# Self-attention pipeline over eight batches: new placement of side jobs, low-weight work re-split between Pool and Vector, spread semaphores split in two, and softmax sums freed in halves

A Trainium2 kernel in raw Bass, reviewed for correctness before it was run.

## The reference

~~~python
import numpy as np
import jax
import jax.numpy as jnp
def _softmax(x, axis=-1):
    return jax.nn.softmax(x, axis=axis)
def _gelu(x):
    return jax.nn.gelu(x, approximate=True)
def _silu(x):
    return jax.nn.silu(x)
def _sigmoid(x):
    return jax.nn.sigmoid(x)
def _layernorm(x, axis=-1, eps=1e-05):
    m = jnp.mean(x, axis=axis, keepdims=True)
    v = jnp.var(x, axis=axis, keepdims=True)
    return (x - m) / jnp.sqrt(v + eps)
def _scatter_add(tgt, idx, src, axis=0):
    return tgt.at[idx].add(src)
def _segment_sum(src, seg, n):
    return jax.ops.segment_sum(src, seg, n)
kernel_name = 'mk_conv_seq_d1_conv_nchw256_r2_e01132'
def setup_inputs(seed: int=0):
    np.random.seed(seed)
    _w = jnp.asarray
    def _rec_inputs():
        import jax
        import jax.numpy as jnp
        _gk = jax.random.key(seed)
        x = 7.22e-05 + 1 * jax.random.normal(jax.random.fold_in(_gk, 1), (8, 128, 32, 32), jnp.float32)
        return x
    x = _rec_inputs()
    def _L0_conv_setup():
        import jax, jax.numpy as jnp
        import numpy as np
        B, C, CI, H, W = (8, 128, 64, 32, 32)
        key = jax.random.key(seed)
        ks = jax.random.split(key, 8)
        s = 0.05
        return {'x': jax.random.normal(ks[0], (B, C, H, W), dtype=jnp.float32), 'Wq': jax.random.normal(ks[1], (CI, C), dtype=jnp.float32) * s, 'bq': jax.random.normal(ks[2], (CI,), dtype=jnp.float32) * s, 'Wk': jax.random.normal(ks[3], (CI, C), dtype=jnp.float32) * s, 'bk': jax.random.normal(ks[4], (CI,), dtype=jnp.float32) * s, 'Wv': jax.random.normal(ks[5], (C, C), dtype=jnp.float32) * s, 'bv': jax.random.normal(ks[6], (C,), dtype=jnp.float32) * s, 'gamma': jnp.zeros((1,), dtype=jnp.float32) + 0.5}
    _L0_conv_all = _L0_conv_setup()
    _L0_conv_in = {k: v for k, v in _L0_conv_all.items() if k in ('Wq', 'bq', 'Wk', 'bk', 'Wv', 'bv', 'gamma')}
    del _L0_conv_all
    return {'x': x, 'L0_conv_Wq': _L0_conv_in['Wq'], 'L0_conv_bq': _L0_conv_in['bq'], 'L0_conv_Wk': _L0_conv_in['Wk'], 'L0_conv_bk': _L0_conv_in['bk'], 'L0_conv_Wv': _L0_conv_in['Wv'], 'L0_conv_bv': _L0_conv_in['bv'], 'L0_conv_gamma': _L0_conv_in['gamma']}
def reference(x, L0_conv_Wq, L0_conv_bq, L0_conv_Wk, L0_conv_bk, L0_conv_Wv, L0_conv_bv, L0_conv_gamma):
    import jax
    import jax.numpy as jnp
    def _L0_conv_ref(x, Wq, bq, Wk, bk, Wv, bv, gamma):
        import jax, jax.numpy as jnp
        import numpy as np
        B, C, CI, H, W = (8, 128, 64, 32, 32)
        b, c, h, w = x.shape
        n = h * w
        xf = x.reshape(b, c, n)
        q = jnp.einsum('oc,bcn->bon', Wq, xf) + bq[None, :, None]
        k = jnp.einsum('oc,bcn->bon', Wk, xf) + bk[None, :, None]
        v = jnp.einsum('oc,bcn->bon', Wv, xf) + bv[None, :, None]
        attn = jnp.einsum('bci,bcj->bij', q, k)
        attn = jax.nn.softmax(attn, axis=-1)
        out = jnp.einsum('bcn,bmn->bcm', v, attn).reshape(b, c, h, w)
        return gamma * out + x
    def _gn(v, G=32, eps=1e-05):
        B_, C_, H_, W_ = v.shape
        g = v.reshape(B_, G, C_ // G, H_, W_)
        m = jnp.mean(g, axis=(2, 3, 4), keepdims=True)
        s = jnp.var(g, axis=(2, 3, 4), keepdims=True)
        return ((g - m) / jnp.sqrt(s + eps)).reshape(v.shape)
    def _ln_c(v, eps=1e-06):
        m = jnp.mean(v, axis=1, keepdims=True)
        s = jnp.var(v, axis=1, keepdims=True)
        return (v - m) / jnp.sqrt(s + eps)
    def _ln_t(v, eps=1e-05):
        m = jnp.mean(v, axis=-1, keepdims=True)
        s = jnp.var(v, axis=-1, keepdims=True)
        return (v - m) / jnp.sqrt(s + eps)
    def _to_tokens(v):
        B_, C_, H_, W_ = v.shape
        return v.reshape(B_, C_, H_ * W_).transpose(0, 2, 1)
    def _from_tokens(t, like):
        B_, C_, H_, W_ = like.shape
        return t.transpose(0, 2, 1).reshape(B_, C_, H_, W_)
    x = _L0_conv_ref(x, L0_conv_Wq, L0_conv_bq, L0_conv_Wk, L0_conv_bk, L0_conv_Wv, L0_conv_bv, L0_conv_gamma)
    return x
_drawn_inputs = setup_inputs
def setup_inputs(seed=0):
    import zlib
    import numpy as np
    out = dict(_drawn_inputs(seed))
    spreads = {}
    factors = {'L0_conv_bq': 4.162, 'L0_conv_bk': 8.0}
    for name, (base, spread) in spreads.items():
        noise = np.random.default_rng([zlib.crc32(name.encode()), seed]).standard_normal(out[name].shape)
        drawn = base * np.exp(spread * noise) if base else spread * noise
        out[name] = jnp.asarray(drawn.astype(out[name].dtype))
    for name, factor in factors.items():
        out[name] = (out[name] * factor).astype(out[name].dtype)
    return out
~~~

## The kernel before

This version passed the check below.

~~~python
from collections import namedtuple
from contextlib import ExitStack
import concourse.bass as bass
import concourse.mybir as mybir
BATCHES = 8
CHANNELS = 128
HEAD = 64
PIXELS = 32 * 32
TILE = 128
CHUNK = 512
CHUNKS = PIXELS // CHUNK
TILES = PIXELS // TILE
CHUNK_TILES = CHUNK // TILE
STEPS = CHUNKS * TILES
AHEAD = 2
RING = 4
VCOLS = 2 * CHANNELS + 2
MASK_ROWS = 2
IDENTITY_MADE = 2
SETUP_MADE = 14
WEIGHT_LOADS = 7
JOBS = {
    0: ["v0_next"],
    1: ["mx4a", "mx4b"],
    2: ["mx5a", "mx5b"],
    3: ["mx6a", "mx6b"],
    4: ["mx7a", "mx7b"],
    5: ["mt1", "qk_next"],
    7: ["out_prev"],
    8: ["v1_next"],
    9: ["mx0a_next", "mx0b_next"],
    10: ["mx1a_next", "mx1b_next"],
    11: ["mx2a_next", "mx2b_next"],
    12: ["mx3a_next", "mx3b_next"],
    13: ["mt0_next"],
    14: ["out_this"],
}
PROLOGUE_JOBS = ["qk_next", "v0_next", "v1_next", "mx0a_next", "mx0b_next", "mx1a_next", "mx1b_next",
                 "mx2a_next", "mx2b_next", "mx3a_next", "mx3b_next", "mt0_next"]
BANKS = {"qk": (0, 1), "v0": (0,), "v1": (0,), "mt0": (0,), "mt1": (0,), "out": (1,)}
def banks_of(job):
    return ("ab".index(job[3]),) if job.startswith("mx") else BANKS[job.split("_")[0]]
def bank_order(bank, jobs):
    return [j for j in jobs if bank in banks_of(j)]
Batch = namedtuple("Batch", "pair parity")
def index(b):
    return 2 * b.pair + b.parity
def after(b):
    return Batch(b.pair, 1) if b.parity == 0 else Batch(b.pair + 1, 0)
def before(b):
    return Batch(b.pair, 0) if b.parity == 1 else Batch(b.pair - 1, 1)
def over_batches(engine, batch_body):
    batch_body(Batch(0, 0), False, True)
    with engine.Fori(0, BATCHES // 2 - 1) as pair:
        batch_body(Batch(pair, 1), True, True)
        batch_body(Batch(pair + 1, 0), True, True)
    batch_body(Batch(BATCHES // 2 - 1, 1), True, False)
def on_pool(k):
    return k % RING == RING - 1
def lo_count(b, k):
    if on_pool(k):
        return STEPS // RING * index(b) + k // RING + 1
    return (STEPS - STEPS // RING) * index(b) + (RING - 1) * (k // RING) + k % RING + 1
def mx_count(b, job):
    return 2 * TILES * index(b) + 2 * int(job[2]) + "ab".index(job[3]) + 1
def jobs_of(step, has_prev, has_next):
    return [j for j in JOBS.get(step, []) if (has_prev or j != "out_prev") and (has_next or not j.endswith("_next"))]
def wait(engine, semaphore, count):
    if isinstance(count, int) and count <= 0:
        return
    engine.wait_ge(semaphore, count)
def job_before(bank, job, b, has_prev, has_next):
    prologue = bank_order(bank, PROLOGUE_JOBS)
    if b is None:
        i = prologue.index(job)
        return (prologue[i - 1], None) if i else (None, None)
    order = bank_order(bank, [j for s in range(STEPS) for j in jobs_of(s, has_prev, has_next)])
    i = order.index(job)
    if i:
        return order[i - 1], b
    if not has_prev:
        return prologue[-1], None
    return bank_order(bank, [j for s in range(STEPS) for j in JOBS.get(s, [])])[-1], before(b)
def attention_program(nc, x, Wq, bq, Wk, bk, Wv, bv, gamma, out):
    fp32 = mybir.dt.float32
    fp32r = mybir.dt.float32r
    bf16 = mybir.dt.bfloat16
    ALU = mybir.AluOpType
    ACT = mybir.ActivationFunctionType
    AX = mybir.AxisListType
    x_dram = x.rearrange("b c h w -> b c (h w)")
    out_dram = out.rearrange("b c h w -> b c (h w)")
    with ExitStack() as ctx:
        def sbuf(name, shape, dtype):
            return ctx.enter_context(nc.sbuf_tensor(name, shape, dtype))
        def psum(name, shape, dtype):
            return ctx.enter_context(nc.psum_tensor(name, shape, dtype))
        def sem(name):
            return ctx.enter_context(nc.semaphore(name))
        identity = sbuf("identity", [128, 128], fp32)
        identity_r = sbuf("identity_r", [128, 128], fp32r)
        w_qk = sbuf("w_qk", [2 * HEAD, CHANNELS], fp32)
        w_v = sbuf("w_v", [CHANNELS, CHANNELS], fp32)
        w_qk_t = sbuf("w_qk_t", [CHANNELS, 2 * HEAD], fp32)
        w_v_t = sbuf("w_v_t", [CHANNELS, CHANNELS], fp32)
        b_qk = sbuf("b_qk", [2 * HEAD, 1], fp32)
        b_v = sbuf("b_v", [CHANNELS, 1], fp32)
        gamma_col = sbuf("gamma_col", [128, 1], fp32)
        gamma_bv = sbuf("gamma_bv", [128, 1], fp32)
        x_sb = sbuf("x_sb", [CHANNELS, 2, PIXELS], fp32)
        x_bias = sbuf("x_bias", [CHANNELS, 2, PIXELS], fp32)
        v_full = sbuf("v_full", [TILE, 2, CHUNK_TILES, CHANNELS], fp32)
        qk_hi = sbuf("qk_hi", [2 * HEAD, PIXELS], fp32r)
        qk_lo = sbuf("qk_lo", [2 * HEAD, PIXELS], fp32r)
        q_hihi = [sbuf(f"q_hihi{p}", [128, PIXELS], fp32r) for p in range(2)]
        k_hilo = [sbuf(f"k_hilo{p}", [128, PIXELS], fp32r) for p in range(2)]
        q_lomax = [sbuf(f"q_lomax{p}", [128, PIXELS], fp32r) for p in range(2)]
        k_hione = [sbuf(f"k_hione{p}", [128, PIXELS], fp32r) for p in range(2)]
        values = [sbuf(f"values{p}", [TILE, TILES, VCOLS], fp32r) for p in range(2)]
        values_b = [sbuf(f"values_b{p}", [TILE, TILES, CHANNELS + 2], bf16) for p in range(2)]
        neg_max = sbuf("neg_max", [TILE, 2, TILES], fp32)
        neg_max_all = sbuf("neg_max_all", [TILE, TILES], fp32)
        neg_max_split = sbuf("neg_max_split", [TILE, 2, TILES], fp32r)
        weight = sbuf("weight", [TILE, RING, CHUNK], fp32)
        weight_hi = sbuf("weight_hi", [TILE, RING, CHUNK], fp32r)
        weight_lo = sbuf("weight_lo", [TILE, RING, CHUNK], bf16)
        low_sum = sbuf("low_sum", [TILE, CHUNK_TILES, CHANNELS], fp32)
        total = sbuf("total", [TILE, CHUNK_TILES, CHANNELS], fp32)
        one_over = sbuf("one_over", [TILE, CHUNK_TILES], fp32)
        scaled = sbuf("scaled", [TILE, CHUNK_TILES, CHANNELS], fp32)
        y_sb = sbuf("y_sb", [CHANNELS, CHUNKS, CHUNK], fp32)
        scores = psum("scores", [TILE, 2, CHUNK], fp32)
        sums = psum("sums", [TILE, CHUNK_TILES, CHUNK], fp32)
        work = psum("work", [128, 2 * CHUNK], fp32)
        weights_loaded = sem("weights_loaded")
        x_loaded = [sem(f"x_loaded{p}") for p in range(2)]
        spread_loaded = [sem(f"spread_loaded{p}") for p in range(2)]
        y_stored = [sem(f"y_stored{h}") for h in range(CHUNKS)]
        pool_setup = sem("pool_setup")
        x_bias_done = sem("x_bias_done")
        v_hi_done = sem("v_hi_done")
        v_lo_done = sem("v_lo_done")
        values_b_done = sem("values_b_done")
        weight_lo_pool_done = sem("weight_lo_pool_done")
        scaled_done = sem("scaled_done")
        w_turned = sem("w_turned")
        qk_done = sem("qk_done")
        v_done = sem("v_done")
        mx_done = sem("mx_done")
        mt_done = sem("mt_done")
        scores_done = sem("scores_done")
        sums_step = sem("sums_step")
        sums_done = sem("sums_done")
        out_turned = sem("out_turned")
        qk_hi_done = sem("qk_hi_done")
        v_full_done = sem("v_full_done")
        weight_hi_done = sem("weight_hi_done")
        low_sum_done = sem("low_sum_done")
        max_rows_done = sem("max_rows_done")
        w_ready = sem("w_ready")
        qk_lo_done = sem("qk_lo_done")
        neg_max_done = sem("neg_max_done")
        neg_max_all_done = sem("neg_max_all_done")
        neg_max_hi_done = sem("neg_max_hi_done")
        neg_max_split_done = sem("neg_max_split_done")
        weight_lo_done = sem("weight_lo_done")
        sums_freed = sem("sums_freed")
        y_done = sem("y_done")
        block = ctx.enter_context(nc.Block())
        def bank(i):
            return work[:, i * CHUNK:(i + 1) * CHUNK]
        def chunk(h):
            return slice(h * CHUNK, (h + 1) * CHUNK)
        def tile(t):
            return slice(t * TILE, (t + 1) * TILE)
        @block.sync
        def _(sp):
            def image(dram, b):
                n = index(b)
                return dram[n] if isinstance(n, int) else dram[bass.ds(sp.snap(n), 1)].rearrange("b c n -> (b c) n")
            def x_of(b):
                return image(x_dram, b)
            def load_x(b, source):
                sp.dma_start(x_sb[:, b.parity], source).then_inc(x_loaded[b.parity], 16)
            def spread(b):
                p, done = b.parity, spread_loaded[b.parity]
                sp.wait_ge(qk_hi_done, CHUNKS * index(b) + CHUNKS)
                sp.dma_start(q_hihi[p][0:HEAD, :].bitcast(fp32), qk_hi[0:HEAD, :].bitcast(fp32)).then_inc(done, 16)
                sp.dma_start(k_hilo[p][0:HEAD, :].bitcast(fp32), qk_hi[HEAD:2 * HEAD, :].bitcast(fp32)).then_inc(done, 16)
                sp.dma_start(q_hihi[p][HEAD:2 * HEAD, :].bitcast(fp32), qk_hi[0:HEAD, :].bitcast(fp32)).then_inc(done, 16)
                sp.dma_start(k_hione[p][0:HEAD, :].bitcast(fp32), qk_hi[HEAD:2 * HEAD, :].bitcast(fp32)).then_inc(done, 16)
                sp.wait_ge(qk_lo_done, CHUNKS * index(b) + CHUNKS)
                sp.dma_start(k_hilo[p][HEAD:2 * HEAD, :].bitcast(fp32), qk_lo[HEAD:2 * HEAD, :].bitcast(fp32)).then_inc(done, 16)
                sp.dma_start(q_lomax[p][0:HEAD, :].bitcast(fp32), qk_lo[0:HEAD, :].bitcast(fp32)).then_inc(done, 16)
            def store_y(b, h):
                place = image(out_dram, b)
                sp.wait_ge(y_done, CHUNKS * index(b) + h + 1)
                sp.dma_start(place[:, chunk(h)], y_sb[:, h]).then_inc(y_stored[h], 16)
            def batch(b, has_prev, has_next, load):
                if load:
                    source = x_of(after(after(b)))
                    sp.wait_ge(v_lo_done, CHUNKS * index(b) + CHUNKS)
                    load_x(after(after(b)), source)
                if has_next:
                    spread(after(b))
                if has_prev:
                    store_y(before(b), 1)
                store_y(b, 0)
            load_x(Batch(0, 0), x_of(Batch(0, 0)))
            sp.dma_start(b_qk[0:HEAD, :], bq.rearrange("(p a) -> p a", a=1)).then_inc(weights_loaded, 16)
            sp.dma_start(b_qk[HEAD:2 * HEAD, :], bk.rearrange("(p a) -> p a", a=1)).then_inc(weights_loaded, 16)
            sp.dma_start(b_v[:, :], bv.rearrange("(p a) -> p a", a=1)).then_inc(weights_loaded, 16)
            sp.dma_start(gamma_col[:, :], gamma.rearrange("(p a) -> p a", a=1).broadcast_to([128, 1])).then_inc(weights_loaded, 16)
            load_x(Batch(0, 1), x_of(Batch(0, 1)))
            spread(Batch(0, 0))
            batch(Batch(0, 0), False, True, True)
            with sp.Fori(0, BATCHES // 2 - 2) as pair:
                batch(Batch(pair, 1), True, True, True)
                batch(Batch(pair + 1, 0), True, True, True)
            batch(Batch(2, 1), True, True, True)
            batch(Batch(3, 0), True, True, False)
            batch(Batch(3, 1), True, False, False)
            store_y(Batch(3, 1), 1)
            for h in range(CHUNKS):
                sp.wait_ge(y_stored[h], 16 * BATCHES)
        @block.gpsimd
        def _(pool):
            pool.memset(identity[:, :], 0.0).then_inc(pool_setup, 1)
            pool.wait_ge(pool_setup, 1)
            pool.affine_select(out=identity[:, :], in_=identity[:, :], compare_op=ALU.not_equal, fill=1.0,
                               base=0, pattern=[[-1, 128]], channel_multiplier=1).then_inc(pool_setup, 1)
            pool.wait_ge(pool_setup, IDENTITY_MADE)
            pool.tensor_scalar(identity_r[:, :], identity[:, :], 0.0, 1.0, ALU.add, ALU.mult).then_inc(pool_setup, 1)
            made = IDENTITY_MADE + 1
            for p in range(2):
                pool.wait_ge(pool_setup, made)
                pool.memset(values[p][:, :, 2 * CHANNELS:VCOLS].bitcast(fp32), 1.0).then_inc(pool_setup, 1)
                pool.memset(values_b[p][:, :, CHANNELS:CHANNELS + 2], 1.0).then_inc(pool_setup, 1)
                pool.wait_ge(pool_setup, made + 2)
                pool.memset(q_lomax[p][HEAD:128, :].bitcast(fp32), 0.0).then_inc(pool_setup, 1)
                pool.memset(k_hione[p][HEAD:128, :].bitcast(fp32), 0.0).then_inc(pool_setup, 1)
                pool.wait_ge(pool_setup, made + 4)
                pool.memset(k_hione[p][HEAD:HEAD + MASK_ROWS, :].bitcast(fp32), 1.0).then_inc(pool_setup, 1)
                made += 5
            pool.wait_ge(pool_setup, made)
            pool.wait_ge(weights_loaded, 16 * WEIGHT_LOADS)
            pool.tensor_scalar(gamma_bv[:, :], b_v[:, :], gamma_col[:, :], 1.0, ALU.mult, ALU.mult).then_inc(pool_setup, 1)
            pool.wait_ge(pool_setup, SETUP_MADE)
            def add_bias(b):
                pool.wait_ge(x_loaded[b.parity], 16 * b.pair + 16)
                wait(pool, y_done, CHUNKS * (index(b) - 1))
                pool.tensor_scalar(x_bias[:, b.parity], x_sb[:, b.parity], gamma_bv[:, :], 1.0,
                                   ALU.add, ALU.mult).then_inc(x_bias_done, 1)
            def split_values(b, half):
                tiles = slice(half * CHUNK_TILES, (half + 1) * CHUNK_TILES)
                c = CHUNKS * index(b) + half
                pool.wait_ge(v_full_done, c + 1)
                wait(pool, sums_step, STEPS * (index(b) - 1))
                pool.tensor_scalar(values[b.parity][:, tiles, CHANNELS:2 * CHANNELS], v_full[:, half], 0.0, 1.0,
                                   ALU.add, ALU.mult).then_inc(v_hi_done, 1)
                pool.tensor_scalar(values_b[b.parity][:, tiles, 0:CHANNELS], v_full[:, half], 0.0, 1.0,
                                   ALU.add, ALU.mult).then_inc(values_b_done, 1)
                pool.wait_ge(v_hi_done, c + 1)
                pool.tensor_tensor(values[b.parity][:, tiles, 0:CHANNELS], v_full[:, half],
                                   values[b.parity][:, tiles, CHANNELS:2 * CHANNELS], ALU.subtract).then_inc(v_lo_done, 1)
            def low_weights(b, k):
                g, r = STEPS * index(b) + k, k % RING
                pool.wait_ge(weight_hi_done, g + 1)
                wait(pool, sums_step, g - RING + 1)
                pool.tensor_tensor(weight_lo[:, r], weight[:, r], weight_hi[:, r], ALU.subtract).then_inc(weight_lo_pool_done, 1)
            def scale(b, h):
                pool.wait_ge(sums_freed, CHUNKS * index(b) + h + 1)
                wait(pool, out_turned, CHUNKS * index(b) + h)
                for it in range(CHUNK_TILES):
                    last = pool.tensor_scalar(scaled[:, it], total[:, it], one_over[:, it:it + 1], gamma_col[:, :],
                                              ALU.mult, ALU.mult)
                last.then_inc(scaled_done, 1)
            def batch(b, has_prev, has_next):
                for k in range(STEPS):
                    if k == 0 and has_next:
                        split_values(after(b), 0)
                    if k == 2 and has_prev:
                        scale(before(b), 1)
                    if k == 7 and has_next:
                        add_bias(after(b))
                    if k == 8 and has_next:
                        split_values(after(b), 1)
                    if k == 10:
                        scale(b, 0)
                    if k + 1 < STEPS and on_pool(k + 1):
                        low_weights(b, k + 1)
            add_bias(Batch(0, 0))
            for half in range(CHUNKS):
                split_values(Batch(0, 0), half)
            for n in range(BATCHES):
                batch(Batch(n // 2, n % 2), n > 0, n < BATCHES - 1)
            scale(Batch(BATCHES // 2 - 1, 1), 1)
        @block.tensor
        def _(pe):
            pe.wait_ge(pool_setup, IDENTITY_MADE)
            pe.wait_ge(weights_loaded, 16 * WEIGHT_LOADS)
            pe.transpose(bank(0)[:, 0:128], w_qk[:, :], identity[:, :]).then_inc(w_turned, 1)
            pe.transpose(bank(1)[:, 0:128], w_v[:, :], identity[:, :]).then_inc(w_turned, 1)
            pe.wait_ge(w_ready, 2)
            def wait_read_out(bank_used, job, b):
                n = Batch(0, 0) if b is None else after(b)
                if job is None:
                    pe.wait_ge(w_ready, 2)
                elif job == "qk_next":
                    pe.wait_ge(qk_lo_done, CHUNKS * index(n) + bank_used + 1)
                elif job in ("v0_next", "v1_next"):
                    pe.wait_ge(v_full_done, CHUNKS * index(n) + int(job[1]) + 1)
                elif job.startswith("mx"):
                    pe.wait_ge(neg_max_done, mx_count(n if job.endswith("_next") else b, job))
                elif job.startswith("mt"):
                    pe.wait_ge(max_rows_done, CHUNKS * index(n if job.endswith("_next") else b) + int(job[2]) + 1)
                elif job == "out_prev":
                    pe.wait_ge(y_done, CHUNKS * index(b))
                elif job == "out_this":
                    pe.wait_ge(y_done, CHUNKS * index(b) + 1)
            def take_bank(i, job, b, flags):
                wait_read_out(i, *job_before(i, job, b, *flags))
            def project_qk(n, takes):
                pe.wait_ge(x_loaded[n.parity], 16 * n.pair + 16)
                for h in range(CHUNKS):
                    take_bank(h, "qk_next", *takes)
                    pe.matmul(bank(h), w_qk_t[:, :], x_sb[:, n.parity, chunk(h)], start=True, stop=True).then_inc(qk_done, 1)
            def project_v(n, half, takes):
                pe.wait_ge(x_loaded[n.parity], 16 * n.pair + 16)
                take_bank(0, f"v{half}_next", *takes)
                for t in range(CHUNK_TILES):
                    last = pe.matmul(bank(0)[:, tile(t)], x_sb[:, n.parity, tile(half * CHUNK_TILES + t)], w_v_t[:, :],
                                     start=True, stop=True)
                last.then_inc(v_done, 1)
            def max_scores(n, job, takes):
                p, t, h = n.parity, int(job[2]), "ab".index(job[3])
                pe.wait_ge(spread_loaded[p], 96 * n.pair + 96)
                take_bank(h, job, *takes)
                pe.matmul(bank(h), q_hihi[p][:, tile(t)], k_hilo[p][:, chunk(h)], start=True, stop=True).then_inc(mx_done, 1)
            def turn_max(n, h, job, takes):
                pe.wait_ge(neg_max_split_done, CHUNKS * index(n) + h + 1)
                take_bank(0, job, *takes)
                for t in range(CHUNK_TILES):
                    last = pe.transpose(bank(0)[0:2, tile(t)].bitcast(fp32r), neg_max_split[:, :, h * CHUNK_TILES + t],
                                        identity_r[:, :])
                last.then_inc(mt_done, 1)
            def turn_out(n, h, job, takes):
                pe.wait_ge(scaled_done, CHUNKS * index(n) + h + 1)
                take_bank(1, job, *takes)
                for it in range(CHUNK_TILES):
                    last = pe.transpose(bank(1)[:, tile(it)], scaled[:, it], identity[:, :])
                last.then_inc(out_turned, 1)
            def do_job(job, b, n, takes):
                if job == "qk_next":
                    project_qk(n, takes)
                elif job in ("v0_next", "v1_next"):
                    project_v(n, int(job[1]), takes)
                elif job.startswith("mx"):
                    max_scores(n if job.endswith("_next") else b, job, takes)
                elif job.startswith("mt"):
                    turn_max(n if job.endswith("_next") else b, int(job[2]), job, takes)
                elif job == "out_prev":
                    turn_out(before(b), 1, job, takes)
                elif job == "out_this":
                    turn_out(b, 0, job, takes)
            def score_tile(b, k):
                h, j, p = k // TILES, k % TILES, b.parity
                if k % TILES == 0:
                    pe.wait_ge(max_rows_done, CHUNKS * index(b) + h + 1)
                wait(pe, weight_hi_done, STEPS * index(b) + k - 1)
                pe.matmul(scores[:, k % 2], k_hilo[p][:, tile(j)], q_hihi[p][:, chunk(h)], start=True, stop=False)
                pe.matmul(scores[:, k % 2], k_hione[p][:, tile(j)], q_lomax[p][:, chunk(h)],
                          start=False, stop=True).then_inc(scores_done, 1)
            def weighted_sums(b, k):
                h, j, p, r = k // TILES, k % TILES, b.parity, k % RING
                g = STEPS * index(b) + k
                if j % CHUNK_TILES == 0 and h == 0:
                    half = j // CHUNK_TILES
                    pe.wait_ge(v_lo_done, CHUNKS * index(b) + half + 1)
                    pe.wait_ge(values_b_done, CHUNKS * index(b) + half + 1)
                pe.wait_ge(weight_hi_done, g + 1)
                if j == 0:
                    wait(pe, sums_freed, CHUNKS * index(b) + h)
                def hi(stop):
                    for it in range(CHUNK_TILES):
                        last = pe.matmul(sums[:, it, 0:VCOLS], weight_hi[:, r, tile(it)], values[p][:, j],
                                         start=(j == 0), stop=stop)
                    return last
                def lo():
                    pe.wait_ge(weight_lo_pool_done if on_pool(k) else weight_lo_done, lo_count(b, k))
                    for it in range(CHUNK_TILES):
                        last = pe.matmul(sums[:, it, CHANNELS:VCOLS], weight_lo[:, r, tile(it)], values_b[p][:, j],
                                         start=False, stop=False)
                    return last
                if j < TILES - 1:
                    hi(False)
                    lo().then_inc(sums_step, 1)
                else:
                    lo().then_inc(sums_step, 1)
                    hi(True).then_inc(sums_done, 1)
            for job in PROLOGUE_JOBS:
                if job == "mt0_next":
                    pe.wait_ge(pool_setup, SETUP_MADE)
                do_job(job, None, Batch(0, 0), (None, (False, False)))
            for k in range(AHEAD):
                score_tile(Batch(0, 0), k)
            def batch(b, has_prev, has_next):
                for k in range(STEPS):
                    if k + AHEAD < STEPS:
                        score_tile(b, k + AHEAD)
                    elif has_next:
                        score_tile(after(b), k + AHEAD - STEPS)
                    for job in jobs_of(k, has_prev, has_next):
                        do_job(job, b, after(b), (b, (has_prev, has_next)))
                    weighted_sums(b, k)
            over_batches(pe, batch)
            last_batch = Batch(BATCHES // 2 - 1, 1)
            pe.wait_ge(scaled_done, CHUNKS * BATCHES)
            wait_read_out(1, "out_this", last_batch)
            for it in range(CHUNK_TILES):
                last = pe.transpose(bank(1)[:, tile(it)], scaled[:, it], identity[:, :])
            last.then_inc(out_turned, 1)
        @block.scalar
        def _(act):
            act.dma_start(w_qk[0:HEAD, :], Wq).then_inc(weights_loaded, 16)
            act.dma_start(w_qk[HEAD:2 * HEAD, :], Wk).then_inc(weights_loaded, 16)
            act.dma_start(w_v[:, :], Wv).then_inc(weights_loaded, 16)
            act.wait_ge(weights_loaded, 16 * WEIGHT_LOADS)
            def round_qk(n):
                for h in range(CHUNKS):
                    act.wait_ge(qk_done, CHUNKS * index(n) + h + 1)
                    if h == 0:
                        m = before(n)
                        if not isinstance(index(n), int) or index(n) > 0:
                            act.wait_ge(spread_loaded[m.parity], 96 * m.pair + 96)
                    act.activation(qk_hi[:, chunk(h)], bank(h), ACT.Identity, bias=b_qk[:, :]).then_inc(qk_hi_done, 1)
            def take_v(n, half):
                c = CHUNKS * index(n) + half
                act.wait_ge(v_done, c + 1)
                wait(act, v_lo_done, c - 1)
                act.activation(v_full[:, half], bank(0).rearrange("p (t c) -> p t c", c=CHANNELS),
                               ACT.Copy).then_inc(v_full_done, 1)
            def write_max_rows(n, h):
                act.wait_ge(mt_done, CHUNKS * index(n) + h + 1)
                done = act.activation(q_lomax[n.parity][HEAD:HEAD + MASK_ROWS, chunk(h)], bank(0)[0:2, :], ACT.Copy)
                done.then_inc(max_rows_done, 1)
            def do_job(job, b, n):
                if job == "qk_next":
                    round_qk(n)
                elif job in ("v0_next", "v1_next"):
                    take_v(n, int(job[1]))
                elif job.startswith("mt"):
                    write_max_rows(n if job.endswith("_next") else b, int(job[2]))
            def exponentials(b, k):
                g, r = STEPS * index(b) + k, k % RING
                act.wait_ge(scores_done, g + 1)
                if k >= RING:
                    act.wait_ge(weight_lo_pool_done if on_pool(k) else weight_lo_done, lo_count(b, k - RING))
                elif not isinstance(index(b), int) or index(b) > 0:
                    act.wait_ge(weight_lo_pool_done if on_pool(k) else weight_lo_done, lo_count(before(b), k - RING + STEPS))
                act.activation(weight[:, r], scores[:, k % 2], ACT.Exp)
                wait(act, sums_step, g - RING + 1)
                act.activation(weight_hi[:, r], scores[:, k % 2], ACT.Exp).then_inc(weight_hi_done, 1)
            def take_low_sum(b, h):
                c = CHUNKS * index(b) + h
                act.wait_ge(sums_done, c + 1)
                wait(act, sums_freed, c)
                act.activation(low_sum[:, :, :], sums[:, :, 0:CHANNELS], ACT.Copy).then_inc(low_sum_done, 1)
            for job in PROLOGUE_JOBS:
                if job == "mt0_next":
                    act.wait_ge(pool_setup, SETUP_MADE)
                do_job(job, None, Batch(0, 0))
            for k in range(AHEAD):
                exponentials(Batch(0, 0), k)
            def batch(b, has_prev, has_next):
                for k in range(STEPS):
                    if k == 0 and has_prev:
                        take_low_sum(before(b), 1)
                    if k == TILES:
                        take_low_sum(b, 0)
                    if k + AHEAD < STEPS:
                        exponentials(b, k + AHEAD)
                    elif has_next:
                        exponentials(after(b), k + AHEAD - STEPS)
                    for job in jobs_of(k, has_prev, has_next):
                        do_job(job, b, after(b))
            over_batches(act, batch)
            take_low_sum(Batch(BATCHES // 2 - 1, 1), 1)
        @block.vector
        def _(dve):
            for i, w in enumerate((w_qk_t, w_v_t)):
                dve.wait_ge(w_turned, i + 1)
                done = dve.tensor_copy(w[:, :], bank(i)[:, 0:128])
                done.then_inc(w_ready, 1)
            dve.wait_ge(weights_loaded, 16 * WEIGHT_LOADS)
            def rest_of_qk(n):
                for h in range(CHUNKS):
                    dve.wait_ge(qk_hi_done, CHUNKS * index(n) + h + 1)
                    done = dve.scalar_tensor_tensor(qk_lo[:, chunk(h)], bank(h), b_qk[:, :], qk_hi[:, chunk(h)],
                                                    ALU.add, ALU.subtract)
                    done.then_inc(qk_lo_done, 1)
            def maximum(n, job):
                t, h = int(job[2]), "ab".index(job[3])
                dve.wait_ge(mx_done, mx_count(n, job))
                dve.reduce_max(neg_max[:, h, t:t + 1], bank(h), AX.X, negate=True).then_inc(neg_max_done, 1)
                if t % CHUNK_TILES == CHUNK_TILES - 1 and h == 1:
                    c = CHUNKS * index(n) + t // CHUNK_TILES
                    cols = slice(t + 1 - CHUNK_TILES, t + 1)
                    dve.wait_ge(neg_max_done, mx_count(n, job))
                    dve.tensor_tensor(neg_max_all[:, cols], neg_max[:, 0, cols], neg_max[:, 1, cols],
                                      ALU.min).then_inc(neg_max_all_done, 1)
                    dve.wait_ge(neg_max_all_done, c + 1)
                    wait(dve, mt_done, c - 1)
                    dve.tensor_copy(neg_max_split[:, 0, cols], neg_max_all[:, cols]).then_inc(neg_max_hi_done, 1)
                    dve.wait_ge(neg_max_hi_done, c + 1)
                    dve.tensor_tensor(neg_max_split[:, 1, cols], neg_max_all[:, cols], neg_max_split[:, 0, cols],
                                      ALU.subtract).then_inc(neg_max_split_done, 1)
            def finish(n, h):
                c = CHUNKS * index(n) + h
                dve.wait_ge(out_turned, c + 1)
                dve.wait_ge(x_bias_done, index(n) + 1)
                wait(dve, y_stored[h], 16 * index(n))
                done = dve.tensor_tensor(y_sb[:, h], bank(1), x_bias[:, n.parity, chunk(h)], ALU.add)
                done.then_inc(y_done, 1)
            def do_job(job, b, n):
                if job == "qk_next":
                    rest_of_qk(n)
                elif job.startswith("mx"):
                    maximum(n if job.endswith("_next") else b, job)
                elif job == "out_prev":
                    finish(before(b), 1)
                elif job == "out_this":
                    finish(b, 0)
            def low_weights(b, k):
                g, r = STEPS * index(b) + k, k % RING
                dve.wait_ge(weight_hi_done, g + 1)
                wait(dve, sums_step, g - RING + 1)
                dve.tensor_tensor(weight_lo[:, r], weight[:, r], weight_hi[:, r], ALU.subtract).then_inc(weight_lo_done, 1)
            def add_sums(b, h):
                c = CHUNKS * index(b) + h
                dve.wait_ge(low_sum_done, c + 1)
                wait(dve, scaled_done, c)
                dve.reciprocal(one_over[:, :], sums[:, :, 2 * CHANNELS])
                dve.tensor_tensor(total[:, :, :], sums[:, :, CHANNELS:2 * CHANNELS], low_sum[:, :, :],
                                  ALU.add).then_inc(sums_freed, 1)
            for job in PROLOGUE_JOBS:
                do_job(job, None, Batch(0, 0))
            low_weights(Batch(0, 0), 0)
            def batch(b, has_prev, has_next):
                for k in range(STEPS):
                    if k == 0 and has_prev:
                        add_sums(before(b), 1)
                    if k == TILES:
                        add_sums(b, 0)
                    if k + 1 < STEPS:
                        if not on_pool(k + 1):
                            low_weights(b, k + 1)
                    elif has_next:
                        low_weights(after(b), 0)
                    for job in jobs_of(k, has_prev, has_next):
                        do_job(job, b, after(b))
            over_batches(dve, batch)
            last_batch = Batch(BATCHES // 2 - 1, 1)
            add_sums(last_batch, 1)
            finish(last_batch, 1)
_INS = ["x", "L0_conv_Wq", "L0_conv_bq", "L0_conv_Wk", "L0_conv_bk", "L0_conv_Wv", "L0_conv_bv", "L0_conv_gamma"]
_OUT = (BATCHES, CHANNELS, 32, 32)
def kernel(**inputs):
    import numpy as np
    import concourse.bacc as bacc
    from concourse.bass_utils import run_bass_kernel_spmd
    nc = bacc.Bacc("TRN2", target_bir_lowering=False, num_devices=1)
    arrays, args = {}, []
    for name in _INS:
        a = np.ascontiguousarray(inputs[name])
        arrays[f"in_{name}"] = a
        args.append(nc.dram_tensor(f"in_{name}", a.shape, mybir.dt.from_np(a.dtype), kind="ExternalInput").ap())
    args.append(nc.dram_tensor("out_0", _OUT, mybir.dt.float32, kind="ExternalOutput").ap())
    attention_program(nc, *args)
    result = run_bass_kernel_spmd(nc, [arrays], core_ids=[0])
    return result.results[0]["out_0"]
~~~

## The change

The change tightens the steady-state schedule. Side jobs may now sit before or after a step's weighted sums, and the Pool engine takes steps 1, 4, 9 and 12 of the low-weight subtraction. The spread copies signal two semaphores, so the max-score matmuls need not wait for operands that only the score tiles use. The four accumulator banks are finished, drained and freed two at a time, so the next chunk's sums can begin while the second half of the previous chunk is still being read.

~~~diff
--- before.py
+++ after.py
@@ -12,32 +12,38 @@
 TILES = PIXELS // TILE
 CHUNK_TILES = CHUNK // TILE
 STEPS = CHUNKS * TILES
 AHEAD = 2
+HALVES = 2
+HALF_TILES = CHUNK_TILES // HALVES
 RING = 4
 VCOLS = 2 * CHANNELS + 2
 MASK_ROWS = 2
 IDENTITY_MADE = 2
 SETUP_MADE = 14
 WEIGHT_LOADS = 7
 JOBS = {
-    0: ["v0_next"],
-    1: ["mx4a", "mx4b"],
-    2: ["mx5a", "mx5b"],
-    3: ["mx6a", "mx6b"],
-    4: ["mx7a", "mx7b"],
-    5: ["mt1", "qk_next"],
-    7: ["out_prev"],
-    8: ["v1_next"],
-    9: ["mx0a_next", "mx0b_next"],
-    10: ["mx1a_next", "mx1b_next"],
-    11: ["mx2a_next", "mx2b_next"],
-    12: ["mx3a_next", "mx3b_next"],
-    13: ["mt0_next"],
-    14: ["out_this"],
+    0: (["mx4a", "mx4b"], []),
+    1: (["mx5a"], ["mx5b"]),
+    2: (["mx6a"], ["mx6b"]),
+    3: (["mx7a", "mx7b"], []),
+    4: ([], ["qk_next"]),
+    5: (["mt1"], []),
+    6: (["out_prev"], []),
+    7: (["v0_next"], []),
+    8: ([], []),
+    9: (["mx0a_next"], ["mx0b_next"]),
+    10: (["mx1a_next"], ["mx1b_next"]),
+    11: (["mx2a_next"], ["mx2b_next"]),
+    12: (["mx3a_next", "mx3b_next"], []),
+    13: ([], ["mt0_next"]),
+    14: (["v1_next"], []),
+    15: (["out_this"], []),
 }
 PROLOGUE_JOBS = ["qk_next", "v0_next", "v1_next", "mx0a_next", "mx0b_next", "mx1a_next", "mx1b_next",
                  "mx2a_next", "mx2b_next", "mx3a_next", "mx3b_next", "mt0_next"]
+POOL_STEPS = (1, 4, 9, 12)
+SPREAD_MX, SPREAD_REST = 4 * 16, 2 * 16
 BANKS = {"qk": (0, 1), "v0": (0,), "v1": (0,), "mt0": (0,), "mt1": (0,), "out": (1,)}
 def banks_of(job):
     return ("ab".index(job[3]),) if job.startswith("mx") else BANKS[job.split("_")[0]]
 def bank_order(bank, jobs):
@@ -54,18 +60,18 @@
     with engine.Fori(0, BATCHES // 2 - 1) as pair:
         batch_body(Batch(pair, 1), True, True)
         batch_body(Batch(pair + 1, 0), True, True)
     batch_body(Batch(BATCHES // 2 - 1, 1), True, False)
-def on_pool(k):
-    return k % RING == RING - 1
 def lo_count(b, k):
-    if on_pool(k):
-        return STEPS // RING * index(b) + k // RING + 1
-    return (STEPS - STEPS // RING) * index(b) + (RING - 1) * (k // RING) + k % RING + 1
+    mine = [i for i in range(STEPS) if (i in POOL_STEPS) == (k in POOL_STEPS)]
+    return len(mine) * index(b) + mine.index(k) + 1
 def mx_count(b, job):
     return 2 * TILES * index(b) + 2 * int(job[2]) + "ab".index(job[3]) + 1
 def jobs_of(step, has_prev, has_next):
-    return [j for j in JOBS.get(step, []) if (has_prev or j != "out_prev") and (has_next or not j.endswith("_next"))]
+    return [[j for j in jobs if (has_prev or j != "out_prev") and (has_next or not j.endswith("_next"))]
+            for jobs in JOBS[step]]
+def all_jobs(has_prev, has_next):
+    return [j for step in range(STEPS) for jobs in jobs_of(step, has_prev, has_next) for j in jobs]
 def wait(engine, semaphore, count):
     if isinstance(count, int) and count <= 0:
         return
     engine.wait_ge(semaphore, count)
@@ -73,15 +79,15 @@
     prologue = bank_order(bank, PROLOGUE_JOBS)
     if b is None:
         i = prologue.index(job)
         return (prologue[i - 1], None) if i else (None, None)
-    order = bank_order(bank, [j for s in range(STEPS) for j in jobs_of(s, has_prev, has_next)])
+    order = bank_order(bank, all_jobs(has_prev, has_next))
     i = order.index(job)
     if i:
         return order[i - 1], b
     if not has_prev:
         return prologue[-1], None
-    return bank_order(bank, [j for s in range(STEPS) for j in JOBS.get(s, [])])[-1], before(b)
+    return bank_order(bank, all_jobs(True, True))[-1], before(b)
 def attention_program(nc, x, Wq, bq, Wk, bk, Wv, bv, gamma, out):
     fp32 = mybir.dt.float32
     fp32r = mybir.dt.float32r
     bf16 = mybir.dt.bfloat16
@@ -133,9 +139,10 @@
         sums = psum("sums", [TILE, CHUNK_TILES, CHUNK], fp32)
         work = psum("work", [128, 2 * CHUNK], fp32)
         weights_loaded = sem("weights_loaded")
         x_loaded = [sem(f"x_loaded{p}") for p in range(2)]
-        spread_loaded = [sem(f"spread_loaded{p}") for p in range(2)]
+        spread_mx = [sem(f"spread_mx{p}") for p in range(2)]
+        spread_rest = [sem(f"spread_rest{p}") for p in range(2)]
         y_stored = [sem(f"y_stored{h}") for h in range(CHUNKS)]
         pool_setup = sem("pool_setup")
         x_bias_done = sem("x_bias_done")
         v_hi_done = sem("v_hi_done")
@@ -182,17 +189,17 @@
                 return image(x_dram, b)
             def load_x(b, source):
                 sp.dma_start(x_sb[:, b.parity], source).then_inc(x_loaded[b.parity], 16)
             def spread(b):
-                p, done = b.parity, spread_loaded[b.parity]
+                p = b.parity
                 sp.wait_ge(qk_hi_done, CHUNKS * index(b) + CHUNKS)
-                sp.dma_start(q_hihi[p][0:HEAD, :].bitcast(fp32), qk_hi[0:HEAD, :].bitcast(fp32)).then_inc(done, 16)
-                sp.dma_start(k_hilo[p][0:HEAD, :].bitcast(fp32), qk_hi[HEAD:2 * HEAD, :].bitcast(fp32)).then_inc(done, 16)
-                sp.dma_start(q_hihi[p][HEAD:2 * HEAD, :].bitcast(fp32), qk_hi[0:HEAD, :].bitcast(fp32)).then_inc(done, 16)
-                sp.dma_start(k_hione[p][0:HEAD, :].bitcast(fp32), qk_hi[HEAD:2 * HEAD, :].bitcast(fp32)).then_inc(done, 16)
+                sp.dma_start(k_hilo[p][0:HEAD, :].bitcast(fp32), qk_hi[HEAD:2 * HEAD, :].bitcast(fp32)).then_inc(spread_mx[p], 16)
+                sp.dma_start(q_hihi[p][0:HEAD, :].bitcast(fp32), qk_hi[0:HEAD, :].bitcast(fp32)).then_inc(spread_mx[p], 16)
+                sp.dma_start(q_hihi[p][HEAD:2 * HEAD, :].bitcast(fp32), qk_hi[0:HEAD, :].bitcast(fp32)).then_inc(spread_mx[p], 16)
                 sp.wait_ge(qk_lo_done, CHUNKS * index(b) + CHUNKS)
-                sp.dma_start(k_hilo[p][HEAD:2 * HEAD, :].bitcast(fp32), qk_lo[HEAD:2 * HEAD, :].bitcast(fp32)).then_inc(done, 16)
-                sp.dma_start(q_lomax[p][0:HEAD, :].bitcast(fp32), qk_lo[0:HEAD, :].bitcast(fp32)).then_inc(done, 16)
+                sp.dma_start(k_hilo[p][HEAD:2 * HEAD, :].bitcast(fp32), qk_lo[HEAD:2 * HEAD, :].bitcast(fp32)).then_inc(spread_mx[p], 16)
+                sp.dma_start(q_lomax[p][0:HEAD, :].bitcast(fp32), qk_lo[0:HEAD, :].bitcast(fp32)).then_inc(spread_rest[p], 16)
+                sp.dma_start(k_hione[p][0:HEAD, :].bitcast(fp32), qk_hi[HEAD:2 * HEAD, :].bitcast(fp32)).then_inc(spread_rest[p], 16)
             def store_y(b, h):
                 place = image(out_dram, b)
                 sp.wait_ge(y_done, CHUNKS * index(b) + h + 1)
                 sp.dma_start(place[:, chunk(h)], y_sb[:, h]).then_inc(y_stored[h], 16)
@@ -268,28 +275,28 @@
                 pool.wait_ge(weight_hi_done, g + 1)
                 wait(pool, sums_step, g - RING + 1)
                 pool.tensor_tensor(weight_lo[:, r], weight[:, r], weight_hi[:, r], ALU.subtract).then_inc(weight_lo_pool_done, 1)
             def scale(b, h):
-                pool.wait_ge(sums_freed, CHUNKS * index(b) + h + 1)
+                pool.wait_ge(sums_freed, HALVES * (CHUNKS * index(b) + h + 1))
                 wait(pool, out_turned, CHUNKS * index(b) + h)
                 for it in range(CHUNK_TILES):
                     last = pool.tensor_scalar(scaled[:, it], total[:, it], one_over[:, it:it + 1], gamma_col[:, :],
                                               ALU.mult, ALU.mult)
                 last.then_inc(scaled_done, 1)
             def batch(b, has_prev, has_next):
                 for k in range(STEPS):
-                    if k == 0 and has_next:
-                        split_values(after(b), 0)
-                    if k == 2 and has_prev:
+                    if k == 1 and has_prev:
                         scale(before(b), 1)
                     if k == 7 and has_next:
+                        split_values(after(b), 0)
+                    if k == 9:
+                        scale(b, 0)
+                    if k == 14 and has_next:
+                        split_values(after(b), 1)
+                    if k + 1 in POOL_STEPS:
+                        low_weights(b, k + 1)
+                    if k == 7 and has_next:
                         add_bias(after(b))
-                    if k == 8 and has_next:
-                        split_values(after(b), 1)
-                    if k == 10:
-                        scale(b, 0)
-                    if k + 1 < STEPS and on_pool(k + 1):
-                        low_weights(b, k + 1)
             add_bias(Batch(0, 0))
             for half in range(CHUNKS):
                 split_values(Batch(0, 0), half)
             for n in range(BATCHES):
@@ -333,9 +340,9 @@
                                      start=True, stop=True)
                 last.then_inc(v_done, 1)
             def max_scores(n, job, takes):
                 p, t, h = n.parity, int(job[2]), "ab".index(job[3])
-                pe.wait_ge(spread_loaded[p], 96 * n.pair + 96)
+                pe.wait_ge(spread_mx[p], SPREAD_MX * n.pair + SPREAD_MX)
                 take_bank(h, job, *takes)
                 pe.matmul(bank(h), q_hihi[p][:, tile(t)], k_hilo[p][:, chunk(h)], start=True, stop=True).then_inc(mx_done, 1)
             def turn_max(n, h, job, takes):
                 pe.wait_ge(neg_max_split_done, CHUNKS * index(n) + h + 1)
@@ -366,8 +373,10 @@
             def score_tile(b, k):
                 h, j, p = k // TILES, k % TILES, b.parity
                 if k % TILES == 0:
                     pe.wait_ge(max_rows_done, CHUNKS * index(b) + h + 1)
+                if k == 0:
+                    pe.wait_ge(spread_rest[p], SPREAD_REST * b.pair + SPREAD_REST)
                 wait(pe, weight_hi_done, STEPS * index(b) + k - 1)
                 pe.matmul(scores[:, k % 2], k_hilo[p][:, tile(j)], q_hihi[p][:, chunk(h)], start=True, stop=False)
                 pe.matmul(scores[:, k % 2], k_hione[p][:, tile(j)], q_lomax[p][:, chunk(h)],
                           start=False, stop=True).then_inc(scores_done, 1)
@@ -378,27 +387,31 @@
                     half = j // CHUNK_TILES
                     pe.wait_ge(v_lo_done, CHUNKS * index(b) + half + 1)
                     pe.wait_ge(values_b_done, CHUNKS * index(b) + half + 1)
                 pe.wait_ge(weight_hi_done, g + 1)
-                if j == 0:
-                    wait(pe, sums_freed, CHUNKS * index(b) + h)
-                def hi(stop):
+                def hi(it, stop=False):
+                    return pe.matmul(sums[:, it, 0:VCOLS], weight_hi[:, r, tile(it)], values[p][:, j],
+                                     start=(j == 0), stop=stop)
+                def lo(it):
+                    return pe.matmul(sums[:, it, CHANNELS:VCOLS], weight_lo[:, r, tile(it)], values_b[p][:, j],
+                                     start=False, stop=False)
+                if j < TILES - 1:
                     for it in range(CHUNK_TILES):
-                        last = pe.matmul(sums[:, it, 0:VCOLS], weight_hi[:, r, tile(it)], values[p][:, j],
-                                         start=(j == 0), stop=stop)
-                    return last
-                def lo():
-                    pe.wait_ge(weight_lo_pool_done if on_pool(k) else weight_lo_done, lo_count(b, k))
+                        if j == 0 and it % HALF_TILES == 0:
+                            wait(pe, sums_freed, HALVES * (CHUNKS * index(b) + h - 1) + it // HALF_TILES + 1)
+                        hi(it)
+                    pe.wait_ge(weight_lo_pool_done if k in POOL_STEPS else weight_lo_done, lo_count(b, k))
                     for it in range(CHUNK_TILES):
-                        last = pe.matmul(sums[:, it, CHANNELS:VCOLS], weight_lo[:, r, tile(it)], values_b[p][:, j],
-                                         start=False, stop=False)
-                    return last
-                if j < TILES - 1:
-                    hi(False)
-                    lo().then_inc(sums_step, 1)
+                        last = lo(it)
+                    last.then_inc(sums_step, 1)
                 else:
-                    lo().then_inc(sums_step, 1)
-                    hi(True).then_inc(sums_done, 1)
+                    pe.wait_ge(weight_lo_pool_done if k in POOL_STEPS else weight_lo_done, lo_count(b, k))
+                    for it in range(CHUNK_TILES):
+                        last_lo = lo(it)
+                        last = hi(it, stop=True)
+                        if it % HALF_TILES == HALF_TILES - 1:
+                            last.then_inc(sums_done, 1)
+                    last_lo.then_inc(sums_step, 1)
             for job in PROLOGUE_JOBS:
                 if job == "mt0_next":
                     pe.wait_ge(pool_setup, SETUP_MADE)
                 do_job(job, None, Batch(0, 0), (None, (False, False)))
@@ -409,11 +422,14 @@
                     if k + AHEAD < STEPS:
                         score_tile(b, k + AHEAD)
                     elif has_next:
                         score_tile(after(b), k + AHEAD - STEPS)
-                    for job in jobs_of(k, has_prev, has_next):
+                    ahead, behind = jobs_of(k, has_prev, has_next)
+                    for job in ahead:
                         do_job(job, b, after(b), (b, (has_prev, has_next)))
                     weighted_sums(b, k)
+                    for job in behind:
+                        do_job(job, b, after(b), (b, (has_prev, has_next)))
             over_batches(pe, batch)
             last_batch = Batch(BATCHES // 2 - 1, 1)
             pe.wait_ge(scaled_done, CHUNKS * BATCHES)
             wait_read_out(1, "out_this", last_batch)
@@ -431,9 +447,10 @@
                     act.wait_ge(qk_done, CHUNKS * index(n) + h + 1)
                     if h == 0:
                         m = before(n)
                         if not isinstance(index(n), int) or index(n) > 0:
-                            act.wait_ge(spread_loaded[m.parity], 96 * m.pair + 96)
+                            act.wait_ge(spread_rest[m.parity], SPREAD_REST * m.pair + SPREAD_REST)
+                            act.wait_ge(spread_mx[m.parity], SPREAD_MX * m.pair + SPREAD_MX)
                     act.activation(qk_hi[:, chunk(h)], bank(h), ACT.Identity, bias=b_qk[:, :]).then_inc(qk_hi_done, 1)
             def take_v(n, half):
                 c = CHUNKS * index(n) + half
                 act.wait_ge(v_done, c + 1)
@@ -450,23 +467,27 @@
                 elif job in ("v0_next", "v1_next"):
                     take_v(n, int(job[1]))
                 elif job.startswith("mt"):
                     write_max_rows(n if job.endswith("_next") else b, int(job[2]))
+            def wait_low(b, k):
+                act.wait_ge(weight_lo_pool_done if k in POOL_STEPS else weight_lo_done, lo_count(b, k))
             def exponentials(b, k):
                 g, r = STEPS * index(b) + k, k % RING
                 act.wait_ge(scores_done, g + 1)
                 if k >= RING:
-                    act.wait_ge(weight_lo_pool_done if on_pool(k) else weight_lo_done, lo_count(b, k - RING))
+                    wait_low(b, k - RING)
                 elif not isinstance(index(b), int) or index(b) > 0:
-                    act.wait_ge(weight_lo_pool_done if on_pool(k) else weight_lo_done, lo_count(before(b), k - RING + STEPS))
+                    wait_low(before(b), k - RING + STEPS)
                 act.activation(weight[:, r], scores[:, k % 2], ACT.Exp)
                 wait(act, sums_step, g - RING + 1)
                 act.activation(weight_hi[:, r], scores[:, k % 2], ACT.Exp).then_inc(weight_hi_done, 1)
             def take_low_sum(b, h):
-                c = CHUNKS * index(b) + h
-                act.wait_ge(sums_done, c + 1)
-                wait(act, sums_freed, c)
-                act.activation(low_sum[:, :, :], sums[:, :, 0:CHANNELS], ACT.Copy).then_inc(low_sum_done, 1)
+                for half in range(HALVES):
+                    c = HALVES * (CHUNKS * index(b) + h) + half
+                    its = slice(half * HALF_TILES, (half + 1) * HALF_TILES)
+                    act.wait_ge(sums_done, c + 1)
+                    wait(act, sums_freed, c - HALVES + 1)
+                    act.activation(low_sum[:, its], sums[:, its, 0:CHANNELS], ACT.Copy).then_inc(low_sum_done, 1)
             for job in PROLOGUE_JOBS:
                 if job == "mt0_next":
                     act.wait_ge(pool_setup, SETUP_MADE)
                 do_job(job, None, Batch(0, 0))
@@ -481,9 +502,9 @@
                     if k + AHEAD < STEPS:
                         exponentials(b, k + AHEAD)
                     elif has_next:
                         exponentials(after(b), k + AHEAD - STEPS)
-                    for job in jobs_of(k, has_prev, has_next):
+                    for job in sum(jobs_of(k, has_prev, has_next), []):
                         do_job(job, b, after(b))
             over_batches(act, batch)
             take_low_sum(Batch(BATCHES // 2 - 1, 1), 1)
         @block.vector
@@ -536,14 +557,17 @@
                 dve.wait_ge(weight_hi_done, g + 1)
                 wait(dve, sums_step, g - RING + 1)
                 dve.tensor_tensor(weight_lo[:, r], weight[:, r], weight_hi[:, r], ALU.subtract).then_inc(weight_lo_done, 1)
             def add_sums(b, h):
-                c = CHUNKS * index(b) + h
-                dve.wait_ge(low_sum_done, c + 1)
-                wait(dve, scaled_done, c)
-                dve.reciprocal(one_over[:, :], sums[:, :, 2 * CHANNELS])
-                dve.tensor_tensor(total[:, :, :], sums[:, :, CHANNELS:2 * CHANNELS], low_sum[:, :, :],
-                                  ALU.add).then_inc(sums_freed, 1)
+                for half in range(HALVES):
+                    c = HALVES * (CHUNKS * index(b) + h) + half
+                    its = slice(half * HALF_TILES, (half + 1) * HALF_TILES)
+                    dve.wait_ge(low_sum_done, c + 1)
+                    if half == 0:
+                        wait(dve, scaled_done, CHUNKS * index(b) + h)
+                    dve.reciprocal(one_over[:, its], sums[:, its, 2 * CHANNELS])
+                    dve.tensor_tensor(total[:, its], sums[:, its, CHANNELS:2 * CHANNELS], low_sum[:, its],
+                                      ALU.add).then_inc(sums_freed, 1)
             for job in PROLOGUE_JOBS:
                 do_job(job, None, Batch(0, 0))
             low_weights(Batch(0, 0), 0)
             def batch(b, has_prev, has_next):
@@ -552,13 +576,13 @@
                         add_sums(before(b), 1)
                     if k == TILES:
                         add_sums(b, 0)
                     if k + 1 < STEPS:
-                        if not on_pool(k + 1):
+                        if k + 1 not in POOL_STEPS:
                             low_weights(b, k + 1)
                     elif has_next:
                         low_weights(after(b), 0)
-                    for job in jobs_of(k, has_prev, has_next):
+                    for job in sum(jobs_of(k, has_prev, has_next), []):
                         do_job(job, b, after(b))
             over_batches(dve, batch)
             last_batch = Batch(BATCHES // 2 - 1, 1)
             add_sums(last_batch, 1)
~~~

## The check

The check is the build for the chip, then a run in the instruction-level simulator with its race detector on. The run must end, and the outputs must be finite and agree with the reference within bounds. The ways it can end:

A. it passes
B. a data race: two accesses to the same memory (SBUF, PSUM or DRAM) that nothing orders, a PSUM bank conflict among them
C. a semaphore race: a wait that different increments can meet, or an increment or clear that is not ordered with a wait and can change what the wait sees
D. deadlock or hang: instructions wait on each other for ever, whether the build finds the cycle, the simulator stops, or the run times out
E. NaN or inf turns up in an output or on the way
F. wrong values: finite, but they differ from the reference by more than the check allows
G. a read of memory that was never written or still holds another tile's data, or an access out of bounds
H. the build refuses the kernel: no space, an operand or instruction that the hardware rules do not allow, or a check of the builder such as low-precision accumulation
I. the chip stops the program with an error

## The review, before the run

**Accumulator halves (`sums`, `low_sum`, `total`, `one_over`).**
- PE increments `sums_done` after `it` = 1 and `it` = 3, two per chunk. For half index c, ACT waits c+1.
- DVE increments `sums_freed` once per half. At j = 0, PE waits `HALVES * (CHUNKS * index(b) + h - 1) + it // HALF_TILES + 1`. Batch 0 gives -1 and 0 for h = 0 (skipped), then 1 and 2 for h = 1, which are the two halves of chunk 0.
- ACT reuses `low_sum` after `c - HALVES + 1`, the count of the same half one chunk earlier.
- Pool waits `HALVES * (chunk + 1)`, so both halves of `total` and `one_over` are written. DVE waits `scaled_done` before half 0, and half 1 follows in program order.
- Each `it` is one 2 KiB bank. ACT or DVE on banks 0-1 never meets PE on banks 2-3. DVE touches a half only after ACT's `low_sum_done` for it.
- Each bank still starts with a `hi` at j = 0 and ends with its own `stop=True`.

**`sums_step` raised before the last `hi`.** This place deserves the least trust. At j = 7, `last_lo.then_inc(sums_step, 1)` fires before `hi(3)` has read `weight_hi` and `values`.
- The overwrite of `weight_hi` at k+4 also waits `scores_done`. That score tile is issued at step k+2, after `hi(3)` in PE order.
- The overwrite of `values` waits `v_full_done`, which depends on the `v0_next` matmuls a batch later.
- `weight_lo` and `values_b` are read only by `lo`. The earlier version also signalled before its last `hi`.

**Low-weight split.** `lo_count` gives 4 per batch on Pool and 12 on DVE. The DVE order 0,2,3,5,6,7,8,10,11,13,14,15 matches `mine`. A ring slot now changes writer between engines. Each new `weight_lo` write waits `sums_step` for step g-4, and PE had waited for the older writer, so the two are ordered. ACT overwrites `weight` only after `wait_low` of k-4.

**Spread semaphores.** Four copies give 64 on `spread_mx` and two give 32 on `spread_rest`; every wait is for a full total.
- `max_scores` needs `q_hihi` and both halves of `k_hilo`, exactly the four counted.
- `score_tile` waits `spread_rest` at k = 0, before `k_hione` and `q_lomax` are read.
- ACT waits both before overwriting `qk_hi`. DVE's `qk_lo` follows through `qk_hi_done`.
- Buffers of batch n-2 are free because `qk_next` for n follows all of that batch's score tiles on PE.

**Work banks.** `all_jobs` flattens ahead then behind, which is PE's own order.
- Bank 0: mx4a to mx7a, qk, mt1, v0, mx0a to mx3a, mt0, v1.
- Bank 1: mx4b to mx7b, qk, out_prev, mx0b to mx3b, out_this.
- Each take waits for the previous reader. Across batches these are `v_full_done` 2b+2 and `y_done` 2b-1. The first and last batches, with jobs missing, also resolve correctly.

**Deadlock.** Pool's order is low 1, scale previous, low 4, split 0, bias, low 9, scale, low 12, split 1.
- Split 0 needs ACT step 7, which needs nothing later from Pool than low 4.
- Low 9 follows and feeds PE step 9.
- The bias waits for `out_prev` at step 6, fed by the scale at Pool step 1.
- `mt0_next` after step 13's sums feeds the score tile at step 14. ACT reaches it after exponential 15, already issued by PE.
- At step 0, DVE frees the old sums using ACT's drain, before PE's j = 0 waits.

No cycle was found.

**Input reuse.** `x_sb` is reloaded after `v_lo_done` 2b+2. `add_bias` at k = 7 still precedes `split_values(..., 1)` at k = 14 on Pool, so that count still covers the bias read.

**Build and numerics.** No reference to `on_pool` or `spread_loaded` remains. `JOBS` has all 16 keys, and the sliced shapes agree. Arithmetic is unchanged. Attaching an increment to `last_lo` after later instructions are emitted is slightly unusual but should be accepted.

Chances: A 86%, B 5%, C 2%, D 3%, E 0.5%, F 1%, G 0.5%, H 1.5%, I 0.5%.

Forecast: A

## The result

The version passed the check.

## Why

The run ended and its outputs agreed with the reference, with the race detector on. No run with a part left out is shown, so the reasons below come from reading the code, and every slip named is not run.

**Early `sums_step`.** In the last tile of a chunk, `last_lo.then_inc(sums_step, 1)` fires before `hi(3)` has read `weight_hi` and `values`. `weight_hi` is next overwritten by the exponential of step k+4. That exponential also waits `scores_done`, from a score tile that PE issues at step k+2, after `hi(3)`. The Trainium skill's page "TensorE: Matmul & The Clock Gate" states that matmuls complete in program order. For `values`, Pool waits `v_full_done`, whose projection PE issues a batch later. The earlier version, which passed, also signalled before its final `hi` calls. A second path orders the same read: one step later on ACT, and before that exponential, `take_low_sum` waits the `sums_done` that `hi(3)` itself raises.

**Accumulators in halves.** PE waits `HALVES * (CHUNKS * index(b) + h - 1) + it // HALF_TILES + 1`.
- For batch 0, h = 1 this gives 1 and then 2, the two halves of chunk 0.
- DVE raises `sums_freed` once per half, after reading that half's two banks.
- Each `it` has a bank of its own, so PE can work on banks 0-1 while ACT or DVE reads banks 2-3.
- Keeping the old `CHUNKS * index(b) + h` here would have let PE restart banks still being read.
- Pool's `HALVES * (CHUNKS * index(b) + h + 1)` covers both halves of `total`.

**Two spread semaphores.** `max_scores` reads `q_hihi` and both halves of `k_hilo`, which are the four copies that add up to `SPREAD_MX`. The `k_hione` copy still reads `qk_hi` and now comes last, under `spread_rest`. ACT therefore waits both semaphores before it rewrites `qk_hi`. The wait on `spread_rest` states that order directly; it also holds by a longer path, because PE's `score_tile` at k = 0 waits the same total before PE issues the next `project_qk`, whose `qk_done` ACT waits. Every wait asks for a full total, and the copies of two batches on one semaphore are not in flight together, so no mixture of partial increments can meet it.

**Low weights.** Ring slots 0 and 1 now alternate between Pool and DVE, while slot 2 stays with DVE and slot 3 moves to it from Pool. A new write waits `sums_step` through step g-4. PE raised that only after waiting for the older writer through `lo_count`, which counts 4 per batch on Pool and 12 on DVE. Each engine issues its steps in the order `mine` lists them.

**Jobs behind the sums.** At step 1, PE issues `mx5b` after `weighted_sums(b, 1)`, and DVE blocks on it in its own step 1. The sums need low weight 1, which Pool makes at its k = 0, so DVE holds nothing PE needs. In general `low_weights(b, k + 1)` precedes the jobs of step k on DVE. If it followed them, DVE at step 1 would wait for `mx5b` with low weight 2 still unmade. That alone would be harmless, since low weight 2 would still be made before DVE starts the jobs of step 2. Made after those jobs instead, it would deadlock: DVE would wait for `mx6b`, and PE would wait for low weight 2 in the sums ahead of `mx6b`. The margin is one step.

**Work banks.** `all_jobs` lists ahead before behind, as PE emits them, so `job_before` names the true previous user of each bank. Bank 0 passes from batch to batch through `v1_next` (`v_full_done` 2b+2). Bank 1 passes through `out_this` (`y_done` 2b-1).

**`x_sb`.** SP reloads it after `v_lo_done`. `add_bias` at k = 7 stays ahead of the second `split_values` at k = 14 in Pool's order. Moving it past that call would race the reload.

The result does not show which waits are redundant, nor whether the new schedule is faster.

## On a chip

No chip run is shown. The Trainium skill's page "PSUM — Partial Sum Buffer" says two engines on one bank and quadrant at once raise an error on silicon; by the code the half-by-half draining keeps them on different banks, but real timing has not tested that. The fp32r rounding behind the high and low split, and any gain in time, are also untested there.

## The review in hindsight

The forecast was right. The deciding step was to name `last_lo.then_inc(sums_step, 1)` as least trustworthy and then not stop at the semaphore's name. The review asked what else the overwriter waits for and found `scores_done`, issued "at step k+2, after `hi(3)` in PE order". It also put numbers into the new `sums_freed` waits for batch 0, which is where a half-versus-chunk slip would show.

One place is thinner than it should be. The deadlock section works through Pool's order, but does not spell out why a job placed behind the sums cannot block DVE for ever. What closes it is that low weight k is made either by DVE before it starts the jobs of step k, since it makes `low_weights(b, k + 1)` ahead of the jobs of step k, or by Pool, which does not wait for those jobs. The remark that a ring slot "now changes writer between engines" is true of slots 0 and 1 only.

## What to carry to other kernels

When a semaphore is made finer, recompute every wait on it in the new unit and try the first trip, where the count may be zero or negative. When a group of copies is split over two semaphores, check the readers of the destinations and also whoever overwrites the sources. When an increment comes before the last read, find the second wait that orders the overwriter. When work moves across a step, list each in-order engine's sequence and check that what the other side needs is issued before the blocking wait.
